# A change to a kernel

A Trainium2 kernel in raw Bass. Each change is traced through the code before it is run; then its result is given, and at the end why.

## The kernel

This version passes the check below. Parts that the changes do not touch are left out, as marked.

~~~python
from contextlib import ExitStack
# ... lines 2 to 7 stand in the diff
ACT = mybir.ActivationFunctionType
AX = mybir.AxisListType
NEG = -1.0e30
EXP_LN = "natural_log_exp_and_others"
def build(nc, t):
    B, N, D = t["x"].shape
    L = t["Wqkv"].shape[0]
    DH = t["q_scale"].shape[1]
    INNER = t["Wo"].shape[1]
    H = INNER // DH
    HC = 16
    DC = D // HC
    FI = t["W2"].shape[1]
    FCH = [(c, min(128, FI - c)) for c in range(0, FI, 128)]
    GB = 4
    NG = B // GB
    HG = 4
    assert D == 128 and N == 128 and H == 16 and DH == 64 and len(FCH) == 3
    with ExitStack() as ctx:
        def sb(name, shape, dt=F32):
            return ctx.enter_context(nc.sbuf_tensor(name, shape, dt))
# ... lines 29 to 38 stand in the diff
        eps = sb("eps", [128, 1])
        identb = sb("identb", [128, 128], BF16)
        maskf = sb("maskf", [128, 128])
        maskb = sb("maskb", [128, HG, 128], BF16)
        rot = sb("rot", [128, 2, 2, DH])
        mean_w = sb("mean_w", [128, 128])
# ... lines 45 to 53 stand in the diff
        lnss = sb("lnss", [128, 32])
        rnorm = sb("rnorm", [128, 32])
# ... lines 56 to 58 left out
        nmax = sb("nmax", [128, 4, HG])
        prob = sb("prob", [128, 2, HG, 128])
# ... lines 61 to 76 stand in the diff
        leni = sb("leni", [1, B], I32)
        lenf = sb("lenf", [1, B])
        mrow = sb("mrow", [1, HG, 128], BF16)
        sT = sb("sT", [128, 2, 128])
# ... lines 81 to 87 stand in the diff
        nself = sb("nself", [128, HC])
        cmax = sb("cmax", [128, HC])
        cnm = sb("cnm", [128, HC])
        dself = sb("dself", [128, HC])
        eself = sb("eself", [128, HC])
        cden = sb("cden", [128, HC])
        crd = sb("crd", [128, HC])
        cnum = sb("cnum", [128, HC, DC])
# ... lines 96 to 102 stand in the diff
        SC = bank[4:6]
        PT = bank[6]
        OB = bank[7]
        ld_const = sem("ld_const")
        ld_cond = sem("ld_cond")
        ld_attn = sem("ld_attn")
        ld_ffn = sem("ld_ffn")
# ... lines 110 to 115 stand in the diff
        rot_done = sem("rot_done")
        ss_done = sem("ss_done")
# ... lines 118 to 134 left out
        oT_done = sem("oT_done")
        wo_done = sem("wo_done")
        resid_done = sem("resid_done")
        sx_done = sem("sx_done")
        mean_done = sem("mean_done")
        xc_done = sem("xc_done")
        xq_done = sem("xq_done")
        var_done = sem("var_done")
        lv_done = sem("lv_done")
        rstd_done = sem("rstd_done")
        xg_done = sem("xg_done")
        xn_done = sem("xn_done")
        up_done = sem("up_done")
        gate_done = sem("gate_done")
        hid_done = sem("hid_done")
        down_done = sem("down_done")
        ffn_done = sem("ffn_done")
# ... lines 152 to 178 left out
        y_load = sem("y_load")
# ... lines 180 to 182 left out
        y_copy = sem("y_copy")
# ... lines 184 to 188 left out
        def _(sp):
            for dst, src in ((ident, "c_ident"), (maskf, "c_mask"), (hsel, "c_hsel")):
                sp.dma_start(dst[:, :], t[src]).then_inc(ld_const, 16)
            sp.dma_start(rot[:, :, :, :], t["c_rot"]).then_inc(ld_const, 16)
            sp.dma_start(iota4[:, :, :], t["c_iota"]).then_inc(ld_const, 16)
            sp.dma_start(leni[:, :], t["seq_len"]).then_inc(ld_cond, 16)
            for i, w in enumerate(("cWq", "cWk", "cWv", "cWo")):
                sp.dma_start(cw[:, i, :], t[w]).then_inc(ld_cond, 16)
            for i, w in enumerate(("cbq", "cbk", "cbv", "cbo", "b_prev", "b_self")):
                sp.dma_start(cb[:, i:i + 1], t[w]).then_inc(ld_cond, 16)
            def load_xin(n):
# ... lines 200 to 213 stand in the diff
            load_ffn(0)
            with sp.Fori(1, B) as n:
# ... lines 216 to 227 stand in the diff
            sp.wait_ge(y_store, NG * 16)
        @block.tensor
# ... lines 230 to 235 stand in the diff
                    pe.wait_ge(c_sT, n)
                nc.tensor.transpose(PJ[0][:, 0:128], xin[:, 0, :], ident[:, :])
                nc.tensor.transpose(PJ[0][:, 128:256], xin[:, 1, :], ident[:, :]).then_inc(c_tx, 1)
            def c_project(n, first):
# ... lines 240 to 242 left out
                mm(PJ[1][:, 0:128], cw[:, 0, :], sbT[:, 1, :])
                mm(PJ[1][:, 128:384], cw[:, 1, :], sbT[:, :, :].rearrange("p a b -> p (a b)")).then_inc(c_qk, 1)
                if not first:
                    pe.wait_ge(c_ve, n * 2)
                mm(TR[0][:, 0:128], sT[:, 0, :], cw[:, 2, :])
                mm(TR[0][:, 128:256], sT[:, 1, :], cw[:, 2, :]).then_inc(c_vp, 1)
            def c_self_scores(n, first):
# ... lines 250 to 252 left out
                mm(TR[1][:, 0:HC], qk_self[:, :], hsel[:, :]).then_inc(c_self, 1)
# ... lines 254 to 261 left out
            def c_probT(m, g, first):
# ... lines 263 to 265 left out
                for k in range(HG):
                    last = nc.tensor.transpose(PT[:, k * 128:(k + 1) * 128], prob[:, g % 2, k, :], ident[:, :])
                last.then_inc(c_ptp, 1)
            def c_av_(m, g, first):
# ... lines 270 to 274 left out
                for k in range(HG):
                    h = HG * g + k
                    last = mm(OB[:, 9 * h:9 * h + 9], probT[:, g % 2, k, :], cv[:, h, :])
                last.then_inc(c_av, 1)
            def c_output(m):
# ... lines 280 to 282 left out
                mm(TR[1][:, 256:384], cw[:, 3, :], attT[:, :]).then_inc(c_wo, 1)
            def c_iteration(n, m, first):
# ... lines 285 to 302 left out
                    c_output(m)
                if n is not None:
# ... lines 305 to 311 stand in the diff
                c_iteration(n, n - 1, False)
            c_iteration(None, B - 1, False)
            def project(it, c, first):
                if c == 0:
                    pe.wait_ge(xs_done, it * 2 + lx)
                if c >= 2:
# ... lines 318 to 324 stand in the diff
                if i >= 2:
                    pe.wait_ge(qkT_done, jt * 4 + i - 1)
                elif i == 0 and prev_out:
                    pe.wait_ge(resid_done, jt - 1)
                for k in range(4):
                    last = nc.tensor.transpose(TR[i % 2][:, k * 128:(k + 1) * 128], uv[:, c, 0, k * 128:(k + 1) * 128], ident[:, :])
                last.then_inc(qkT_psum, 1)
            def scores(jt, g, first):
# ... lines 333 to 335 left out
                mm(SC[g % 2][:, :], identb[:, :], maskb[:, :, :].rearrange("p a b -> p (a b)"), stop=True, group=False)
                for k, h in enumerate(heads(g)):
                    r = slice(64 * (h % 2), 64 * (h % 2) + 64)
                    last = mm(SC[g % 2][:, k * 128:(k + 1) * 128], qT[r, h // 2, :], kT[r, h // 2, :],
                              start=False, stop=True, group=False)
                last.then_inc(score_done, 1)
            def transpose_prob(jt, g, first):
# ... lines 343 to 345 left out
                for k in range(HG):
                    last = nc.tensor.transpose(PT[:, k * 128:(k + 1) * 128], prob[:, g % 2, k, :], ident[:, :])
                last.then_inc(probT_psum, 1)
            def times_v(jt, g, first):
# ... lines 350 to 354 left out
                for k, h in enumerate(heads(g)):
                    last = mm(OB[:, 65 * k:65 * k + 65], probT[:, g % 2, k, :], v[:, h, :])
                last.then_inc(av_done, 1)
            def transpose_o(kt, i, S):
# ... lines 359 to 361 left out
                elif i == 0:
                    pe.wait_ge(resid_done, kt)
                for k in range(4):
                    c = 4 * i + k
                    last = nc.tensor.transpose(TR[i][:, k * 128:(k + 1) * 128],
                                               o[:, 2 * c:2 * c + 2, :].rearrange("p a b -> p (a b)"), ident[:, :])
                last.then_inc(oT_psum, 1)
# ... lines 369 to 375 stand in the diff
                if S:
                    transpose_qk(jt, 0, prev_out)
# ... lines 378 to 384 left out
                if O:
# ... lines 386 to 411 left out
                    transpose_prob(jt, 3, first)
                if O:
# ... lines 414 to 447 stand in the diff
                attention(base + 2, base + 1, base, False, False)
                with pe.Fori(3, B) as n:
                    it = pe.snap(base + n)
# ... lines 451 to 469 stand in the diff
            with pe.Fori(1, NG // 2) as k:
                result(k * 2, 0, False)
                result(k * 2 + 1, 1, False)
        @block.scalar
        def _(act):
            nc.scalar.preload_act_table_set(EXP_LN)
            def c_values(n, first):
# ... lines 477 to 480 left out
                nc.scalar.copy(cv[:, :, 0:DC], TR[0][:, 0:128].rearrange("p (a b) -> p a b", a=HC)).then_inc(c_ve, 1)
                nc.scalar.copy(cvs[:, :, :].rearrange("p a b -> p (a b)"), TR[0][:, 128:256]).then_inc(c_ve, 1)
            def c_exp(m, g, first):
# ... lines 484 to 486 left out
                for k in range(HG):
                    h = HG * g + k
                    last = nc.scalar.activation(prob[:, g % 2, k, :], SC[g % 2][:, k * 128:(k + 1) * 128], ACT.Exp,
                                                bias=cnm[:, h:h + 1])
# ... lines 491 to 506 left out
            def copy_qkT(jt, i):
                act.wait_ge(qkT_psum, jt * 4 + i + 1)
                dst = (qT, kT)[i % 2]
                nc.scalar.copy(dst[:, 4 * (i // 2):4 * (i // 2) + 4, :].rearrange("p a b -> p (a b)"), TR[i % 2][:, :]).then_inc(qkT_done, 1)
            def square(it, c, first):
# ... lines 512 to 514 left out
                nc.scalar.activation(sq[:, c, :], PJ[c % 2][:, :], ACT.Square).then_inc(sq_done, 1)
            def inverse_norms(it):
                act.wait_ge(ssm_done, it + 1)
                nc.scalar.activation(lnss[:, :], ssm[:, :], ACT.Ln).then_inc(ln_done, 1)
                act.wait_ge(ln_done, it + 1)
                nc.scalar.activation(rnorm[:, :], lnss[:, :], ACT.Exp, scale=-0.5).then_inc(rnorm_done, 1)
            def copy_v(it, c, first):
                act.wait_ge(proj_done, it * 6 + c + 1)
                if not first and c == 4:
                    act.wait_ge(av_done, it * 4)
                nc.scalar.copy(v[:, 8 * (c - 4):8 * (c - 4) + 8, 0:DH],
                               PJ[c % 2][:, :].rearrange("p (a b) -> p a b", a=8)).then_inc(v_done, 1)
            def exps(jt, g, first):
# ... lines 528 to 530 left out
                for k in range(HG):
                    last = nc.scalar.activation(prob[:, g % 2, k, :], SC[g % 2][:, k * 128:(k + 1) * 128], ACT.Exp,
                                                bias=nmax[:, g, k:k + 1])
                last.then_inc(prob_done, 1)
            def copy_oT(kt, i, prev_out):
# ... lines 536 to 542 stand in the diff
                    act.wait_ge(av_done, jt * 4 + g - 1)
                nc.scalar.copy(probT[:, g % 2, :, :].rearrange("p a b -> p (a b)"), PT[:, :]).then_inc(probT_done, 1)
            def attention(it, jt, kt, first, prev_out):
                P, S, O = it is not None, jt is not None, kt is not None
# ... lines 547 to 555 left out
                if O:
# ... lines 557 to 576 left out
                if S:
                    copy_probT(jt, 3, first)
# ... lines 579 to 601 stand in the diff
                attention(base, None, None, True, False)
                attention(base + 1, base, None, True, False)
                attention(base + 2, base + 1, base, False, False)
                with act.Fori(3, B) as n:
                    it = act.snap(base + n)
# ... lines 607 to 621 stand in the diff
            nc.vector.memset(v[:, :, DH:DH + 1], 1.0).then_inc(const_dve, 1)
            nc.vector.memset(cv[:, :, DC:DC + 1], 1.0).then_inc(const_dve, 1)
            nc.vector.memset(mean_w[:, :], 1.0 / D).then_inc(const_dve, 1)
            nc.vector.memset(ones_row[:, :], 1.0).then_inc(const_dve, 1)
            dve.wait_ge(ld_const, 80)
            nc.vector.tensor_copy(identb[:, :], ident[:, :]).then_inc(const_dve, 1)
# ... lines 628 to 634 stand in the diff
                    dve.wait_ge(c_vp, n)
                    dve.wait_ge(c_sbT, n)
                nc.vector.tensor_copy(sT[:, :, :].rearrange("p a b -> p (a b)"), PJ[0][:, 0:256]).then_inc(c_sT, 1)
            def c_front_b(n, first):
# ... lines 639 to 643 left out
                nc.vector.tensor_scalar(cq[:, :], PJ[1][:, 0:128], cb[:, 0:1], DC ** -0.5, ALU.add, ALU.mult).then_inc(c_qke, 1)
                nc.vector.tensor_scalar(ck[:, :, :].rearrange("p a b -> p (a b)"), PJ[1][:, 128:384], cb[:, 1:2], None, ALU.add).then_inc(c_qke, 1)
                nc.vector.tensor_scalar(mrow[:, :, :].rearrange("p a b -> p (a b)"), iota4[:, :, :].rearrange("p a b -> p (a b)"),
                                        lenf[:, bass.ds(n, 1)], NEG, ALU.is_ge, ALU.mult).then_inc(c_mrow, 1)
            def c_front_c(n):
                dve.wait_ge(c_self, n + 1)
                nc.vector.tensor_scalar(nself[:, :], TR[1][:, 0:HC], -1.0, None, ALU.mult).then_inc(c_nself, 1)
# ... lines 651 to 666 left out
            def c_back(m):
# ... lines 668 to 682 left out
                nc.vector.tensor_scalar(resid[:, bass.ds(m, 1), 1:1 + N], TR[1][:, 256:384].unsqueeze(1), cb[:, 3:4], None, ALU.add).then_inc(c_out, 1)
# ... lines 684 to 701 left out
            c_iteration(0, None, True)
            c_iteration(1, 0, True)
# ... lines 704 to 712 stand in the diff
                    dve.wait_ge(qkT_psum, it * 4 - 3 + (0, 2, 1, 3)[c])
                q = PJ[c % 2][:, :].rearrange("p (h d) -> p h d", h=8).unsqueeze(1).to_broadcast([128, 2, 8, DH])
                tb = tab[:, c // 2, :, :].unsqueeze(2).to_broadcast([128, 2, 8, DH])
                nc.vector.tensor_tensor(uv[:, c, :, :].rearrange("p a (h d) -> p a h d", h=8), q, tb, ALU.mult).then_inc(rot_done, 1)
            def sum_squares(it, c, first):
                if c == 0 and not first:
                    dve.wait_ge(ssm_done, it)
                nc.vector.tensor_reduce(ss[:, 8 * c:8 * c + 8], sq[:, c, :].rearrange("p (h d) -> p h d", h=8), AX.X, ALU.add).then_inc(ss_done, 1)
# ... lines 721 to 729 left out
            def normalise(jt, g, first):
# ... lines 731 to 737 left out
                nc.vector.tensor_tensor(o[:, h0:h0 + 7:2, :], ov[:, :, 0:DH], rl[:, g, :].unsqueeze(2).to_broadcast([128, HG, DH]),
                                        ALU.mult).then_inc(o_done, 1)
            def add_resid(k, kt):
                dve.wait_ge(wo_done, kt + 1)
                r = resid[:, bass.ds(k, 1), 1:1 + N]
                nc.vector.tensor_tensor(r, TR[0][:, 0:128].unsqueeze(1), r, ALU.add).then_inc(resid_done, 1)
            def attention(n, it, jt, k, kt, first, prev_out):
                P, S, O = it is not None, jt is not None, kt is not None
                if P:
# ... lines 747 to 754 stand in the diff
                    rotate(it, 1, not S)
                if S:
# ... lines 757 to 767 left out
                    sum_squares(it, 3, not S)
                if S:
# ... lines 770 to 812 stand in the diff
                for i in range(2):
# ... lines 814 to 820 stand in the diff
                attention(2, base + 2, base + 1, 0, base, False, False)
                with dve.Fori(3, B) as n:
                    it = dve.snap(base + n)
                    attention(n, it, it - 1, n - 2, it - 2, False, True)
                attention(None, None, base + (B - 1), B - 2, base + (B - 2), False, True)
# ... lines 826 to 842 stand in the diff
                nc.vector.tensor_tensor(y, PJ[p][:, :].rearrange("p (a b) -> p a b", a=GB), y, ALU.add).then_inc(y_done, 1)
            result(0, 0, True)
            result(1, 1, True)
            dve.wait_ge(y_load, 16)
            result_sum(0, 0)
            result_sum(1, 1)
            with dve.Fori(1, NG // 2) as k:
# ... lines 850 to 853 left out
        @block.gpsimd
# ... lines 855 to 860 stand in the diff
                    po.wait_ge(c_qk, n)
                nc.gpsimd.tensor_tensor(sbT[:, :, :], sT[:, :, :], cb[:, 4:6].unsqueeze(2).to_broadcast([128, 2, 128]), ALU.add).then_inc(c_sbT, 1)
            def c_keys(n, first):
                po.wait_ge(c_qke, n * 2 + 2)
                if not first:
                    po.wait_ge(c_self, n)
                nc.gpsimd.tensor_tensor(qk_self[:, :], cq[:, :], ck[:, 1, :], ALU.mult).then_inc(c_prod, 1)
                if not first:
                    po.wait_ge(c_sc, n * 4)
                nc.gpsimd.tensor_tensor(km[:, :, :], ck[:, 0, :].unsqueeze(1).to_broadcast([128, HC, 128]),
                                        hsel[:, :].unsqueeze(2).to_broadcast([128, HC, 128]), ALU.mult).then_inc(c_km, 1)
            c_bias(0, True)
            c_keys(0, True)
            with po.Fori(1, B) as n:
                c_bias(n, False)
                c_keys(n, False)
            def finish_qk(it, first):
                for c in range(4):
                    po.wait_ge(rot_done, it * 4 + c + 1)
                    u = uv[:, c, 0, :].rearrange("p (h s d) -> p h s d", h=8, s=2)
                    w = uv[:, c, 1, :].rearrange("p (h s d) -> p h s d", h=8, s=2)
                    nc.gpsimd.tensor_tensor(u, u, w[:, :, ::-1, :], ALU.add).then_inc(add_done, 1)
                po.wait_ge(rnorm_done, it + 1)
                for c in (0, 2, 1, 3):
# ... lines 885 to 893 stand in the diff
    i, j = np.arange(N)[:, None], np.arange(N)[None, :]
    mask = np.where((j > i) | (i > j + 32), f(NEG), f(0)).astype(f)
    half = np.arange(0, DH, 2, dtype=f)
    inv_freq = (f(1.0) / f(10000.0) ** (half / f(DH))).astype(f)
    tt = np.arange(N, dtype=f)
    freqs = (tt[:, None] * inv_freq[None, :]).astype(f)
    base = (half + f(0.4 * DH)) / f(1.4 * DH)
    power = (tt - N // 2) / f(16)
    scale = (base[None, :] ** power[:, None]).astype(f)
    cos, sin = np.cos(freqs).astype(f), np.sin(freqs).astype(f)
    two = lambda a, b: np.concatenate([a, b], -1)
    rot = np.zeros((N, 2, 2, DH), f)
    rot[:, 0, 0] = two(cos * scale, cos * scale) * f(8)
    rot[:, 0, 1] = two(sin * scale, -sin * scale) * f(8)
    rot[:, 1, 0] = two(cos / scale, cos / scale)
    rot[:, 1, 1] = two(sin / scale, -sin / scale)
    hsel = (np.arange(D)[:, None] // (D // HC) == np.arange(HC)[None, :]).astype(f)
    iota = np.tile(np.arange(N, dtype=f), 4).reshape(1, 4, N)
    return {"c_ident": np.eye(128, dtype=f), "c_mask": mask, "c_rot": rot, "c_hsel": hsel, "c_iota": iota}
def kernel(**inputs):
# ... lines 914 to 928 left out
    L, FI = b1.shape[0], b1.shape[1] // 2
    par = np.zeros((L, 128, 9), b1.dtype)
    for half in range(2):
# ... lines 932 to 944 left out
~~~

## The check

Each version is built for the chip and then run in the instruction-level simulator with its race detector on. The run must end, and the outputs must be finite and agree with the reference within bounds. A version can fail by a data race, a semaphore race, a deadlock, NaN or inf, wrong values, a read of memory that it has not written, or a refusal by the build. The simulator fills memory that was never written with NaN and refuses most reads of bytes that still belong to an earlier tile.

## Change 1, to the kernel above

~~~diff
--- before.py
+++ after.py
@@ -2,6 +2,7 @@
 import concourse.bass as bass
 from concourse import mybir
 F32 = mybir.dt.float32
+F32R = mybir.dt.float32r
 BF16 = mybir.dt.bfloat16
 I32 = mybir.dt.int32
 ALU = mybir.AluOpType
@@ -29,10 +30,13 @@
         def sem(name):
             return ctx.enter_context(nc.semaphore(name))
         resid = sb("resid", [128, B + 1, 1 + N])
-        wqkv = sb("wqkv", [128, 3 * INNER])
-        wo = sb("wo", [128, INNER // 128, D])
-        w1 = sb("w1", [128, 2 * FI])
-        w2 = sb("w2", [128, 3, D])
+        wqkv = sb("wqkv", [128, 2, 3 * INNER], F32R)
+        wo = sb("wo", [128, 2, INNER // 128, D], F32R)
+        w1 = sb("w1", [128, 2, 2 * FI], F32R)
+        w2 = sb("w2", [128, 2, 3, D], F32R)
+        w1_raw = sb("w1_raw", [128, 2 * FI])
+        w2_raw = sb("w2_raw", [128, 3, D])
+        one = sb("one", [128, 1])
         par = sb("par", [128, 9])
         scl = sb("scl", [128, 2, DH])
         ident = sb("ident", [128, 128])
@@ -45,9 +49,15 @@
         hsel = sb("hsel", [128, HC])
         iota4 = sb("iota4", [1, HG, 128])
         ones_row = sb("ones_row", [1, 128], BF16)
-        xs = sb("xs", [128, 128])
-        sq = sb("sq", [128, 4, 512])
-        uv = sb("uv", [128, 4, 2, 512])
+        region = sb("region", [128, 12 * 512])
+        uv = region[:, 0:4096].rearrange("p (c a n) -> p c a n", c=4, a=2)
+        sq = region[:, 4096:6144].rearrange("p (c n) -> p c n", c=4)
+        sx, xc, xq, lv, rstd, xg = (region[:, 1024 * i:1024 * i + 1024].rearrange("p (a n) -> p a n", a=2) for i in range(6))
+        wqkv_raw = region[:, 0:3 * INNER]
+        wo_raw = region[:, 3 * INNER:3 * INNER + 8 * D].rearrange("p (c n) -> p c n", c=8)
+        km = region[:, 4096:6144].rearrange("p (h n) -> p h n", h=HC)
+        xall = region[:, 0:B * D].rearrange("p (b n) -> p b n", b=B)
+        xs = sb("xs", [128, 2, 128], F32R)
         tab = sb("tab", [128, 2, 2, DH])
         ss = sb("ss", [128, 32])
         ssm = sb("ssm", [128, 32])
@@ -61,16 +71,11 @@
         probT = sb("probT", [128, 2, HG, 128])
         rl = sb("rl", [128, 4, HG])
         o = sb("o", [128, H, DH])
-        oT = sb("oT", [128, 8, 128])
-        sx = sb("sx", [128, 2, GB, 128])
-        xc = sb("xc", [128, 2, 512])
-        xq = sb("xq", [128, 2, 512])
-        lv = sb("lv", [128, 2, 512])
-        rstd = sb("rstd", [128, 2, 512])
-        xg = sb("xg", [128, 2, 512])
-        xn = sb("xn", [128, NG, 512])
+        oT = sb("oT", [128, 2, 8, 128], F32R)
+        xn = sb("xn", [128, 2, NG, 512], F32R)
         gate = sb("gate", [128, 3, 512])
-        hid = sb("hid", [128, 3, 512])
+        hid_raw = sb("hid_raw", [128, 3, 512])
+        hid = sb("hid", [128, 2, 2, 3, 512], F32R)
         xin = sb("xin", [128, 2, D])
         cw = sb("cw", [128, 4, D])
         cb = sb("cb", [128, 6])
@@ -81,7 +86,6 @@
         sbT = sb("sbT", [128, 2, 128])
         cq = sb("cq", [128, 128])
         ck = sb("ck", [128, 2, 128])
-        km = sb("km", [128, HC, 128])
         qk_self = sb("qk_self", [128, 128])
         cv = sb("cv", [128, HC, DC + 1])
         cvs = sb("cvs", [128, HC, DC])
@@ -96,7 +100,6 @@
         cnum2 = sb("cnum2", [128, HC, DC])
         att = sb("att", [128, HC, DC])
         attT = sb("attT", [128, 128])
-        xall = xn[:, :, :].rearrange("p g (a b) -> p (g a) b", a=GB)
         bank = [ctx.enter_context(nc.psum_tensor(f"bank{i}", [128, 512], F32)) for i in range(8)]
         PJ = bank[0:2]
         TR = bank[2:4]
@@ -110,6 +113,15 @@
         ld_xin = sem("ld_xin")
         const_dve = sem("const_dve")
         tab_done = sem("tab_done")
+        split_attn = sem("split_attn")
+        split_ffn = sem("split_ffn")
+        split_ffn0 = sem("split_ffn0")
+        split_high = sem("split_high")
+        xsh_done = sem("xsh_done")
+        oTh_done = sem("oTh_done")
+        xnh_done = sem("xnh_done")
+        hid_raw_done = sem("hid_raw_done")
+        hid_high = sem("hid_high")
         xs_done = sem("xs_done")
         proj_done = sem("proj_done")
         sq_done = sem("sq_done")
@@ -200,14 +212,14 @@
                 sp.dma_start(xin[:, 0:1, :], t["x"][bass.ds(n, 1), :, :].rearrange("b t d -> t b d")).then_inc(ld_xin, 16)
                 sp.dma_start(xin[:, 1:2, :], t["fside"][bass.ds(n, 1), :, :].rearrange("b t d -> t b d")).then_inc(ld_xin, 16)
             def load_attn(l):
-                sp.dma_start(wqkv[:, :].unsqueeze(1), t["Wqkv"][bass.ds(l, 1), :, :].rearrange("l p n -> p l n")).then_inc(ld_attn, 16)
-                sp.dma_start(wo[:, :, :], t["Wo"][bass.ds(l, 1), :, :].rearrange("l (c p) n -> p (l c) n", p=128)).then_inc(ld_attn, 16)
+                sp.dma_start(wqkv_raw.unsqueeze(1), t["Wqkv"][bass.ds(l, 1), :, :].rearrange("l p n -> p l n")).then_inc(ld_attn, 16)
+                sp.dma_start(wo_raw, t["Wo"][bass.ds(l, 1), :, :].rearrange("l (c p) n -> p (l c) n", p=128)).then_inc(ld_attn, 16)
                 sp.dma_start(scl[:, 0:1, :], t["q_scale"][bass.ds(l, 1), :].unsqueeze(0).to_broadcast([128, 1, DH])).then_inc(ld_attn, 16)
                 sp.dma_start(scl[:, 1:2, :], t["k_scale"][bass.ds(l, 1), :].unsqueeze(0).to_broadcast([128, 1, DH])).then_inc(ld_attn, 16)
             def load_ffn(l):
-                sp.dma_start(w1[:, :].unsqueeze(1), t["W1"][bass.ds(l, 1), :, :].rearrange("l p n -> p l n")).then_inc(ld_ffn, 16)
-                sp.dma_start(w2[:, 0:2, :], t["W2"][bass.ds(l, 1), 0:256, :].rearrange("l (c p) n -> p (l c) n", p=128)).then_inc(ld_ffn, 16)
-                sp.dma_start(w2[0:FI - 256, 2:3, :], t["W2"][bass.ds(l, 1), 256:FI, :].rearrange("l p n -> p l n")).then_inc(ld_ffn, 16)
+                sp.dma_start(w1_raw[:, :].unsqueeze(1), t["W1"][bass.ds(l, 1), :, :].rearrange("l p n -> p l n")).then_inc(ld_ffn, 16)
+                sp.dma_start(w2_raw[:, 0:2, :], t["W2"][bass.ds(l, 1), 0:256, :].rearrange("l (c p) n -> p (l c) n", p=128)).then_inc(ld_ffn, 16)
+                sp.dma_start(w2_raw[0:FI - 256, 2:3, :], t["W2"][bass.ds(l, 1), 256:FI, :].rearrange("l p n -> p l n")).then_inc(ld_ffn, 16)
                 sp.dma_start(par[:, :].unsqueeze(1), t["par"][bass.ds(l, 1), :, :].rearrange("l p n -> p l n")).then_inc(ld_ffn, 16)
             load_xin(0)
             load_attn(0)
@@ -216,12 +228,12 @@
                 sp.wait_ge(c_tx, n)
                 load_xin(n)
             with sp.Fori(1, L) as l:
-                sp.wait_ge(resid_done, l * B)
+                sp.wait_ge(xn_done, l * NG)
                 load_attn(l)
                 sp.wait_ge(ffn_done, l * NG)
                 load_ffn(l)
             sp.wait_ge(ffn_done, L * NG)
-            sp.dma_start(xall[:, :, :], t["x"].rearrange("b t d -> t b d")).then_inc(y_load, 16)
+            sp.dma_start(xall, t["x"].rearrange("b t d -> t b d")).then_inc(y_load, 16)
             with sp.Fori(0, NG) as k:
                 sp.wait_ge(y_done, k + 1)
                 sp.dma_start(t["out"][bass.ds(k * GB, GB), :, :].rearrange("b t d -> t b d"), xall[:, bass.ds(k * GB, GB), :]).then_inc(y_store, 16)
@@ -230,6 +242,10 @@
         def _(pe):
             def mm(out, lhsT, rhs, start=True, stop=True, group=True):
                 return nc.tensor.matmul(out, lhsT, rhs, start=start, stop=stop, skip_group_check=not group)
+            def mm3(out, lhsT, rhs, start=True, stop=True):
+                mm(out, lhsT(0), rhs(0), start, False)
+                mm(out, lhsT(0), rhs(1), False, False)
+                return mm(out, lhsT(1), rhs(0), False, stop)
             def c_transpose(n, first):
                 pe.wait_ge(ld_xin, n * 32 + 32)
                 if not first:
@@ -305,7 +321,7 @@
                     c_self_scores(n, m is None)
             pe.wait_ge(ld_const, 80)
             pe.wait_ge(ld_cond, 176)
-            pe.wait_ge(const_dve, 9)
+            pe.wait_ge(const_dve, 10)
             c_iteration(0, None, True)
             c_iteration(1, 0, True)
             with pe.Fori(2, B) as n:
@@ -318,7 +334,7 @@
                     pe.wait_ge(rot_done, it * 4 + c - 1)
                 elif not first:
                     pe.wait_ge(v_done, it * 2 - 1 + c)
-                mm(PJ[c % 2][:, :], xs[:, :], wqkv[:, 512 * c:512 * c + 512]).then_inc(proj_done, 1)
+                mm3(PJ[c % 2][:, :], lambda i: xs[:, i, :], lambda i: wqkv[:, i, 512 * c:512 * c + 512]).then_inc(proj_done, 1)
             def transpose_qk(jt, i, prev_out):
                 c = (i % 2) * 2 + i // 2
                 pe.wait_ge(qk_done, jt * 4 + i + 1)
@@ -369,7 +385,7 @@
             def out_project(kt):
                 pe.wait_ge(oT_done, kt * 2 + 2)
                 for c in range(8):
-                    last = mm(TR[0][:, 0:128], wo[:, c, :], oT[:, c, :], start=c == 0, stop=c == 7)
+                    last = mm3(TR[0][:, 0:128], lambda i: wo[:, i, c, :], lambda i: oT[:, i, c, :], c == 0, c == 7)
                 last.then_inc(wo_done, 1)
             def attention(it, jt, kt, first, prev_out):
                 P, S, O = it is not None, jt is not None, kt is not None
@@ -414,34 +430,34 @@
                     out_project(kt)
                 if S:
                     times_v(jt, 3, first)
-            def norm_pair(kt, first):
-                for p in range(2):
-                    pe.wait_ge(sx_done, (kt + p) * 2 + 2)
-                    if not first:
-                        pe.wait_ge(xc_done, kt - 1 + p)
-                    mm(PJ[p][:, :], mean_w[:, :], sx[:, p, :, :].rearrange("p a b -> p (a b)")).then_inc(mean_done, 1)
-                for p in range(2):
-                    pe.wait_ge(xq_done, kt + p + 1)
-                    if not first:
-                        pe.wait_ge(lv_done, kt - 1 + p)
-                    mm(TR[p][:, :], mean_w[:, :], xq[:, p, :]).then_inc(var_done, 1)
-            def ffn_group(k, kt, first):
+            def norm_mean(kt, p, first):
+                pe.wait_ge(sx_done, kt * 2 + 2)
+                if not first:
+                    pe.wait_ge(xc_done, kt - 1)
+                mm(PJ[p][:, :], mean_w[:, :], sx[:, p, :]).then_inc(mean_done, 1)
+            def norm_var(kt, p, first):
+                pe.wait_ge(xq_done, kt + 1)
+                if not first:
+                    pe.wait_ge(lv_done, kt - 1)
+                mm(TR[p][:, :], mean_w[:, :], xq[:, p, :]).then_inc(var_done, 1)
+            def ffn_up(k, kt, first):
                 pe.wait_ge(xn_done, kt + NG if first else kt + 1)
+                x_in = lambda i: xn[:, i, bass.ds(k, 1), :].rearrange("p a b -> p (a b)")
                 for j, (c0, w) in enumerate(FCH):
                     if not first:
-                        pe.wait_ge(hid_done, kt * 3 - 2 + j)
-                    x_in = xn[:, bass.ds(k, 1), :].rearrange("p a b -> p (a b)")
-                    mm(bank[2 * j][0:w, :], w1[:, FI + c0:FI + c0 + w], x_in).then_inc(up_done, 1)
-                    mm(bank[2 * j + 1][0:w, :], w1[:, c0:c0 + w], x_in).then_inc(up_done, 1)
-                if not first:
-                    pe.wait_ge(ffn_done, kt)
+                        pe.wait_ge(hid_raw_done, kt * 3 - 2 + j)
+                    mm3(bank[2 * j][0:w, :], lambda i: w1[:, i, FI + c0:FI + c0 + w], x_in).then_inc(up_done, 1)
+                    mm3(bank[2 * j + 1][0:w, :], lambda i: w1[:, i, c0:c0 + w], x_in).then_inc(up_done, 1)
+            def ffn_down(kt, p, first):
+                if not first:
+                    pe.wait_ge(ffn_done, kt - 1)
                 for j, (c0, w) in enumerate(FCH):
                     pe.wait_ge(hid_done, kt * 3 + 1 + j)
-                    last = mm(bank[6][:, :], w2[0:w, j, :], hid[0:w, j, :], start=j == 0, stop=j == 2)
+                    last = mm3(bank[6 + p][:, :], lambda i: w2[0:w, i, j, :], lambda i: hid[0:w, p, i, j, :], j == 0, j == 2)
                 last.then_inc(down_done, 1)
             with pe.Fori(0, L) as l:
                 lx = pe.snap(l * 2 + 2)
-                pe.wait_ge(ld_attn, l * 64 + 64)
+                pe.wait_ge(split_attn, l * 2 + 2)
                 base = l * B
                 attention(base, None, None, True, False)
                 attention(base + 1, base, None, True, False)
@@ -451,19 +467,40 @@
                     attention(it, it - 1, it - 2, False, True)
                 attention(None, base + (B - 1), base + (B - 2), False, True)
                 attention(None, None, base + (B - 1), False, True)
-                pe.wait_ge(ld_ffn, l * 64 + 64)
-                norm_pair(l * NG, True)
-                with pe.Fori(1, NG // 2) as k:
-                    norm_pair(l * NG + k * 2, False)
-                ffn_group(0, l * NG, True)
-                with pe.Fori(1, NG) as k:
-                    ffn_group(k, l * NG + k, False)
+                k0 = l * NG
+                norm_mean(k0, 0, True)
+                norm_mean(k0 + 1, 1, True)
+                norm_var(k0, 0, True)
+                norm_mean(k0 + 2, 0, False)
+                norm_var(k0 + 1, 1, True)
+                with pe.Fori(1, NG // 2 - 1) as j:
+                    norm_mean(k0 + j * 2 + 1, 1, False)
+                    norm_var(k0 + j * 2, 0, False)
+                    norm_mean(k0 + j * 2 + 2, 0, False)
+                    norm_var(k0 + j * 2 + 1, 1, False)
+                norm_mean(k0 + (NG - 1), 1, False)
+                norm_var(k0 + (NG - 2), 0, False)
+                norm_var(k0 + (NG - 1), 1, False)
+                pe.wait_ge(split_ffn, l * 2 + 2)
+                ffn_up(0, k0, True)
+                ffn_up(1, k0 + 1, False)
+                ffn_down(k0, 0, True)
+                ffn_up(2, k0 + 2, False)
+                ffn_down(k0 + 1, 1, True)
+                with pe.Fori(1, NG // 2 - 1) as j:
+                    for p in range(2):
+                        k = pe.snap(j * 2 + p)
+                        ffn_up(k + 1, k0 + k + 1, False)
+                        ffn_down(k0 + k, p, False)
+                ffn_up(NG - 1, k0 + (NG - 1), False)
+                ffn_down(k0 + (NG - 2), 0, False)
+                ffn_down(k0 + (NG - 1), 1, False)
             def result(k, p, first):
                 pe.wait_ge(y_copy, k + 1)
                 if not first:
                     pe.wait_ge(y_done, k - 1)
                 for i in range(GB):
-                    last = nc.tensor.transpose(PJ[p][:, i * 128:(i + 1) * 128], sx[:, p, i, :], ident[:, :])
+                    last = nc.tensor.transpose(PJ[p][:, i * 128:(i + 1) * 128], gate[:, p, 128 * i:128 * i + 128], ident[:, :])
                 last.then_inc(y_psum, 1)
             result(0, 0, True)
             result(1, 1, True)
@@ -536,7 +573,7 @@
                 act.wait_ge(oT_psum, kt * 2 + i + 1)
                 if prev_out:
                     act.wait_ge(wo_done, kt)
-                nc.scalar.copy(oT[:, 4 * i:4 * i + 4, :].rearrange("p a b -> p (a b)"), TR[i][:, :]).then_inc(oT_done, 1)
+                nc.scalar.copy(oT[:, 0, 4 * i:4 * i + 4, :].rearrange("p a b -> p (a b)"), TR[i][:, :]).then_inc(oTh_done, 1)
             def copy_probT(jt, g, first):
                 act.wait_ge(probT_psum, jt * 4 + g + 1)
                 if g >= 2 or not first:
@@ -579,23 +616,27 @@
                 if P:
                     copy_v(it, 4, not S)
                     copy_v(it, 5, not S)
-            def norm_pair(kt):
-                for p in range(2):
-                    act.wait_ge(xc_done, kt + p + 1)
-                    nc.scalar.activation(xq[:, p, :], xc[:, p, :], ACT.Square).then_inc(xq_done, 1)
-                for p in range(2):
-                    act.wait_ge(var_done, kt + p + 1)
-                    nc.scalar.activation(lv[:, p, :], TR[p][:, :], ACT.Ln, bias=eps[:, :]).then_inc(lv_done, 1)
-                for p in range(2):
-                    act.wait_ge(lv_done, kt + p + 1)
-                    nc.scalar.activation(rstd[:, p, :], lv[:, p, :], ACT.Exp, scale=-0.5).then_inc(rstd_done, 1)
-            def ffn_group(kt, first):
+            def norm_square(kt, p):
+                act.wait_ge(xc_done, kt + 1)
+                nc.scalar.activation(xq[:, p, :], xc[:, p, :], ACT.Square).then_inc(xq_done, 1)
+            def norm_rstd(kt, p):
+                act.wait_ge(var_done, kt + 1)
+                nc.scalar.activation(lv[:, p, :], TR[p][:, :], ACT.Ln, bias=eps[:, :]).then_inc(lv_done, 1)
+                act.wait_ge(lv_done, kt + 1)
+                nc.scalar.activation(rstd[:, p, :], lv[:, p, :], ACT.Exp, scale=-0.5).then_inc(rstd_done, 1)
+            def ffn_gate(kt, first):
                 for j, (c0, w) in enumerate(FCH):
                     act.wait_ge(up_done, kt * 6 + 2 * j + 1)
                     if not first:
-                        act.wait_ge(hid_done, kt * 3 - 2 + j)
+                        act.wait_ge(hid_raw_done, kt * 3 - 2 + j)
                     nc.scalar.activation(gate[0:w, j, :], bank[2 * j][0:w, :], ACT.Gelu,
                                          bias=par[0:w, 3 + j:4 + j]).then_inc(gate_done, 1)
+            def ffn_high(kt, p, two_before):
+                for j, (c0, w) in enumerate(FCH):
+                    act.wait_ge(hid_raw_done, kt * 3 + j + 1)
+                    if two_before:
+                        act.wait_ge(down_done, kt - 1)
+                    nc.scalar.copy(hid[0:w, p, 0, j, :], hid_raw[0:w, j, :]).then_inc(hid_high, 1)
             with act.Fori(0, L) as l:
                 nc.scalar.preload_act_table_set(EXP_LN)
                 base = l * B
@@ -607,15 +648,30 @@
                     attention(it, it - 1, it - 2, False, True)
                 attention(None, base + (B - 1), base + (B - 2), False, True)
                 attention(None, None, base + (B - 1), False, True)
-                with act.Fori(0, NG // 2) as k:
-                    norm_pair(l * NG + k * 2)
+                k0 = l * NG
+                norm_square(k0, 0)
+                norm_square(k0 + 1, 1)
+                norm_rstd(k0, 0)
+                with act.Fori(1, NG // 2) as j:
+                    norm_square(k0 + j * 2, 0)
+                    norm_rstd(k0 + j * 2 - 1, 1)
+                    norm_square(k0 + j * 2 + 1, 1)
+                    norm_rstd(k0 + j * 2, 0)
+                norm_rstd(k0 + (NG - 1), 1)
                 nc.scalar.preload_act_table(ACT.Gelu)
                 act.wait_ge(ld_ffn, l * 64 + 64)
-                ffn_group(l * NG, True)
-                with act.Fori(1, NG) as k:
-                    ffn_group(l * NG + k, False)
+                ffn_gate(k0, True)
+                ffn_high(k0, 0, False)
+                ffn_gate(k0 + 1, False)
+                ffn_high(k0 + 1, 1, False)
+                with act.Fori(1, NG // 2) as j:
+                    for p in range(2):
+                        kt = act.snap(k0 + j * 2 + p)
+                        ffn_gate(kt, False)
+                        ffn_high(kt, p, True)
         @block.vector
         def _(dve):
+            nc.vector.memset(one[:, :], 1.0).then_inc(const_dve, 1)
             nc.vector.memset(eps[:, :], 1e-5).then_inc(const_dve, 1)
             nc.vector.memset(resid[:, 0:B, 0:1], 0.0).then_inc(const_dve, 1)
             nc.vector.memset(resid[:, B:B + 1, :], 0.0).then_inc(const_dve, 1)
@@ -628,7 +684,7 @@
             nc.vector.tensor_copy(maskb[:, :, :], maskf[:, :].unsqueeze(1).to_broadcast([128, HG, 128])).then_inc(const_dve, 1)
             dve.wait_ge(ld_cond, 176)
             nc.vector.tensor_copy(lenf[:, :], leni[:, :]).then_inc(const_dve, 1)
-            dve.wait_ge(const_dve, 10)
+            dve.wait_ge(const_dve, 11)
             def c_front_a(n, first):
                 dve.wait_ge(c_tx, n + 1)
                 if not first:
@@ -704,9 +760,18 @@
             with dve.Fori(2, B) as n:
                 c_iteration(n, n - 1, False)
             c_iteration(None, B - 1, False)
-            def shift_xs(n):
-                nc.vector.tensor_copy(xs[0:64, :].unsqueeze(1), resid[0:64, bass.ds(n, 1), 1:1 + N]).then_inc(xs_done, 1)
-                nc.vector.tensor_copy(xs[64:128, :].unsqueeze(1), resid[64:128, bass.ds(n, 1), 0:N]).then_inc(xs_done, 1)
+            def shift_xs(n, count):
+                for half, off in ((0, 1), (1, 0)):
+                    r = slice(64 * half, 64 * half + 64)
+                    nc.vector.tensor_copy(xs[r, 0:1, :], resid[r, bass.ds(n, 1), off:off + N]).then_inc(xsh_done, 1)
+                for half, off in ((0, 1), (1, 0)):
+                    r = slice(64 * half, 64 * half + 64)
+                    dve.wait_ge(xsh_done, count * 2 + half + 1)
+                    nc.vector.tensor_tensor(xs[r, 1:2, :], resid[r, bass.ds(n, 1), off:off + N], xs[r, 0:1, :], ALU.subtract).then_inc(xs_done, 1)
+            def low_oT(kt, i):
+                dve.wait_ge(oTh_done, kt * 2 + i + 1)
+                nc.vector.tensor_tensor(oT[:, 1, 4 * i:4 * i + 4, :].rearrange("p a b -> p (a b)"), TR[i][:, :],
+                                        oT[:, 0, 4 * i:4 * i + 4, :].rearrange("p a b -> p (a b)"), ALU.subtract).then_inc(oT_done, 1)
             def rotate(it, c, first):
                 dve.wait_ge(sq_done, it * 4 + c + 1)
                 if not first:
@@ -747,8 +812,12 @@
                     rotate(it, 0, not S)
                 if S:
                     group_max(jt, 0)
+                if O:
+                    low_oT(kt, 0)
                 if P:
                     sum_squares(it, 0, not S)
+                if O:
+                    low_oT(kt, 1)
                 if S:
                     group_max(jt, 1)
                 if P:
@@ -770,43 +839,48 @@
                     normalise(jt, 2, first)
                 if P:
                     dve.wait_ge(proj_done, it * 6 + 6)
-                    shift_xs(n + 1)
+                    shift_xs(n + 1, it + lx)
                 if O:
                     add_resid(k, kt)
                 if S:
                     normalise(jt, 3, first)
-            def norm_pair(k, kt, first):
-                for p in range(2):
-                    if not first:
-                        dve.wait_ge(xc_done, kt - 1 + p)
-                        dve.wait_ge(mean_done, kt - 1 + p)
-                    for half, off in ((0, 1), (1, 0)):
-                        r = slice(64 * half, 64 * half + 64)
-                        nc.vector.tensor_copy(sx[r, p, :, :], resid[r, bass.ds((k + p) * GB, GB), off:off + N]).then_inc(sx_done, 1)
-                for p in range(2):
-                    dve.wait_ge(mean_done, kt + p + 1)
-                    dve.wait_ge(sx_done, (kt + p) * 2 + 2)
-                    if not first:
-                        dve.wait_ge(xg_done, kt - 1 + p)
-                    nc.vector.tensor_tensor(xc[:, p, :], sx[:, p, :, :].rearrange("p a b -> p (a b)"), PJ[p][:, :], ALU.subtract).then_inc(xc_done, 1)
-                for p in range(2):
-                    dve.wait_ge(rstd_done, kt + p + 1)
-                    if not first:
-                        dve.wait_ge(xn_done, kt - 1 + p)
-                    nc.vector.scalar_tensor_tensor(out=xg[:, p, :], in0=xc[:, p, :], scalar=par[:, 7:8], in1=rstd[:, p, :],
-                                                   op0=ALU.mult, op1=ALU.mult).then_inc(xg_done, 1)
-                for p in range(2):
-                    dve.wait_ge(xg_done, kt + p + 1)
-                    nc.vector.tensor_scalar(xn[:, bass.ds(k + p, 1), :], xg[:, p:p + 1, :], par[:, 8:9], None, ALU.add).then_inc(xn_done, 1)
-            def ffn_group(k, kt):
+            def norm_center(k, kt, p, first):
+                for half, off in ((0, 1), (1, 0)):
+                    r = slice(64 * half, 64 * half + 64)
+                    nc.vector.tensor_copy(sx[r, p, :].rearrange("p (a b) -> p a b", a=GB), resid[r, bass.ds(k * GB, GB), off:off + N]).then_inc(sx_done, 1)
+            def norm_subtract(kt, p):
+                dve.wait_ge(mean_done, kt + 1)
+                dve.wait_ge(sx_done, kt * 2 + 2)
+                nc.vector.tensor_tensor(xc[:, p, :], sx[:, p, :], PJ[p][:, :], ALU.subtract).then_inc(xc_done, 1)
+            def norm_finish(k, kt, p):
+                dve.wait_ge(rstd_done, kt + 1)
+                nc.vector.scalar_tensor_tensor(out=xg[:, p, :], in0=xc[:, p, :], scalar=par[:, 7:8], in1=rstd[:, p, :],
+                                               op0=ALU.mult, op1=ALU.mult).then_inc(xg_done, 1)
+                dve.wait_ge(xg_done, kt + 1)
+                x = xg[:, p, :].unsqueeze(1)
+                nc.vector.tensor_scalar(xn[:, 0, bass.ds(k, 1), :], x, par[:, 8:9], None, ALU.add).then_inc(xnh_done, 1)
+                dve.wait_ge(xnh_done, kt + 1)
+                nc.vector.scalar_tensor_tensor(out=xn[:, 1, bass.ds(k, 1), :], in0=x, scalar=par[:, 8:9], in1=xn[:, 0, bass.ds(k, 1), :],
+                                               op0=ALU.add, op1=ALU.subtract).then_inc(xn_done, 1)
+            def ffn_hidden(kt, p, first):
                 for j, (c0, w) in enumerate(FCH):
                     dve.wait_ge(up_done, kt * 6 + 2 * j + 2)
                     dve.wait_ge(gate_done, kt * 3 + j + 1)
-                    nc.vector.scalar_tensor_tensor(out=hid[0:w, j, :], in0=bank[2 * j + 1][0:w, :], scalar=par[0:w, j:j + 1],
-                                                   in1=gate[0:w, j, :], op0=ALU.add, op1=ALU.mult).then_inc(hid_done, 1)
+                    if not first:
+                        dve.wait_ge(hid_done, kt * 3 - 2 + j)
+                    nc.vector.scalar_tensor_tensor(out=hid_raw[0:w, j, :], in0=bank[2 * j + 1][0:w, :], scalar=par[0:w, j:j + 1],
+                                                   in1=gate[0:w, j, :], op0=ALU.add, op1=ALU.mult).then_inc(hid_raw_done, 1)
+                    if j:
+                        ffn_low(kt, p, j - 1)
+                ffn_low(kt, p, 2)
+            def ffn_low(kt, p, j):
+                w = FCH[j][1]
+                dve.wait_ge(hid_high, kt * 3 + j + 1)
+                nc.vector.tensor_tensor(hid[0:w, p, 1, j, :], hid_raw[0:w, j, :], hid[0:w, p, 0, j, :], ALU.subtract).then_inc(hid_done, 1)
+            def ffn_resid(k, kt, p):
                 dve.wait_ge(down_done, kt + 1)
                 r = resid[:, bass.ds(k * GB, GB), 1:1 + N]
-                nc.vector.scalar_tensor_tensor(out=r, in0=bank[6][:, :].rearrange("p (a b) -> p a b", a=GB), scalar=par[:, 6:7],
+                nc.vector.scalar_tensor_tensor(out=r, in0=bank[6 + p][:, :].rearrange("p (a b) -> p a b", a=GB), scalar=par[:, 6:7],
                                                in1=r, op0=ALU.add, op1=ALU.add).then_inc(ffn_done, 1)
             with dve.Fori(0, L) as l:
                 dve.wait_ge(ld_attn, l * 64 + 64)
@@ -814,7 +888,8 @@
                     nc.vector.tensor_tensor(tab[:, i, :, :], rot[:, i, :, :], scl[:, i, :].unsqueeze(1).to_broadcast([128, 2, DH]),
                                             ALU.mult).then_inc(tab_done, 1)
                 dve.wait_ge(tab_done, l * 2 + 2)
-                shift_xs(0)
+                shift_xs(0, l * B + l)
+                lx = dve.snap(l + 1)
                 base = l * B
                 attention(0, base, None, None, None, True, False)
                 attention(1, base + 1, base, None, None, True, False)
@@ -826,17 +901,33 @@
                 attention(None, None, None, B - 1, base + (B - 1), False, True)
                 dve.wait_ge(ld_ffn, l * 64 + 64)
                 dve.wait_ge(resid_done, l * B + B)
-                norm_pair(0, l * NG, True)
-                with dve.Fori(1, NG // 2) as k:
-                    norm_pair(k * 2, l * NG + k * 2, False)
-                ffn_group(0, l * NG)
-                with dve.Fori(1, NG) as k:
-                    ffn_group(k, l * NG + k)
+                k0 = l * NG
+                norm_center(0, k0, 0, True)
+                norm_center(1, k0 + 1, 1, True)
+                norm_subtract(k0, 0)
+                norm_subtract(k0 + 1, 1)
+                with dve.Fori(1, NG // 2) as j:
+                    for p in range(2):
+                        k = dve.snap(j * 2 + p)
+                        norm_center(k, k0 + k, p, False)
+                        norm_finish(k - 2, k0 + k - 2, p)
+                        norm_subtract(k0 + k, p)
+                norm_finish(NG - 2, k0 + (NG - 2), 0)
+                norm_finish(NG - 1, k0 + (NG - 1), 1)
+                ffn_hidden(k0, 0, True)
+                ffn_hidden(k0 + 1, 1, False)
+                ffn_resid(0, k0, 0)
+                with dve.Fori(1, NG // 2) as j:
+                    for p in range(2):
+                        k = dve.snap(j * 2 + p)
+                        ffn_hidden(k0 + k, p, False)
+                        ffn_resid(k - 1, k0 + k - 1, 1 - p)
+                ffn_resid(NG - 1, k0 + (NG - 1), 1)
                 dve.wait_ge(ffn_done, l * NG + NG)
             def result(k, p, first):
                 if not first:
                     dve.wait_ge(y_psum, k - 1)
-                nc.vector.tensor_copy(sx[:, p, :, :], resid[:, bass.ds(k * GB, GB), 1:1 + N]).then_inc(y_copy, 1)
+                nc.vector.tensor_copy(gate[:, p, :].rearrange("p (a b) -> p a b", a=GB), resid[:, bass.ds(k * GB, GB), 1:1 + N]).then_inc(y_copy, 1)
             def result_sum(k, p):
                 dve.wait_ge(y_psum, k + 1)
                 y = xall[:, bass.ds(k * GB, GB), :]
@@ -855,6 +946,7 @@
         def _(po):
             po.wait_ge(ld_const, 80)
             po.wait_ge(ld_cond, 176)
+            po.wait_ge(const_dve, 11)
             def c_bias(n, first):
                 po.wait_ge(c_sT, n + 1)
                 if not first:
@@ -885,9 +977,29 @@
                     po.wait_ge(add_done, it * 4 + c + 1)
                     u = uv[:, c, 0, :].rearrange("p (h d) -> p h d", h=8)
                     nc.gpsimd.tensor_tensor(u, u, rnorm[:, 8 * c:8 * c + 8].unsqueeze(2).to_broadcast([128, 8, DH]), ALU.mult).then_inc(qk_done, 1)
-            with po.Fori(0, L) as l:
+            def split(dst, raw, done, before, shape):
+                nc.gpsimd.tensor_tensor(dst(0), raw, shape(one[:, :]), ALU.mult).then_inc(split_high, 1)
+                po.wait_ge(split_high, before + 1)
+                nc.gpsimd.tensor_tensor(dst(1), raw, dst(0), ALU.subtract).then_inc(done, 1)
+            def split_attention(l):
+                po.wait_ge(ld_attn, l * 64 + 64)
+                split(lambda i: wqkv[:, i, :], wqkv_raw, split_attn, l * 5, lambda a: a.to_broadcast([128, 3 * INNER]))
+                split(lambda i: wo[:, i, :, :], wo_raw, split_attn, l * 5 + 1, lambda a: a.unsqueeze(2).to_broadcast([128, 8, D]))
+            def split_feedforward(l):
+                po.wait_ge(ld_ffn, l * 64 + 64)
+                split(lambda i: w1[:, i, :], w1_raw[:, :], split_ffn, l * 5 + 2, lambda a: a.to_broadcast([128, 2 * FI]))
+                split(lambda i: w2[:, i, 0:2, :], w2_raw[:, 0:2, :], split_ffn0, l * 5 + 3, lambda a: a.unsqueeze(2).to_broadcast([128, 2, D]))
+                split(lambda i: w2[0:FI - 256, i, 2, :], w2_raw[0:FI - 256, 2, :], split_ffn, l * 5 + 4,
+                      lambda a: a[0:FI - 256, :].to_broadcast([FI - 256, D]))
+            split_attention(0)
+            with po.Fori(0, L - 1) as l:
                 with po.Fori(0, B) as n:
                     finish_qk(l * B + n, False)
+                split_feedforward(l)
+                split_attention(l + 1)
+            with po.Fori(0, B) as n:
+                finish_qk((L - 1) * B + n, False)
+            split_feedforward(L - 1)
 def _constants(N, DH, HC, D):
     import numpy as np
     f = np.float32
~~~

### Trace

1. The hunks in order.
- F32R dtype is added. `wqkv`, `wo`, `w1`, `w2` gain a high/low axis, with raw copies and `one` beside them.
- `region` [128, 6144] now carries uv, sq, sx, xc, xq, lv, rstd, xg, `wqkv_raw`, `wo_raw`, km and xall. xs, oT, xn and hid are split in two.
- Nine semaphores are added.
- SP loads the raw weights; load_attn waits on xn_done.
- PE: `mm3`, const_dve 10, split waits, a pipelined norm and ffn, and `result` reading gate.
- ACT: copy_oT writes the high half; norm and ffn are restaged, with `ffn_high`.
- DVE: shift_xs, low_oT, norm and ffn pieces, and gate in `result`.
- Pool: const_dve 11 and the weight splits.

2. Space. B and FI are not printed, so no exact total can be formed. Trying B=32 and FI=341, and taking lines 56 to 58 as q, k and v tiles (4096 + 4096 + 4160):
- resid 17028, wqkv 24576, wo 8192, w1 5456, w2 3072, raws 4264, region 24576;
- oT 8192, xn 32768, gate and hid_raw 12288, hid 24576;
- the rest, about 46100.

This comes to about 211100 bytes against about 208 KiB. It fits narrowly under those assumptions, and xall at B*D = 4096 fits in 6144 columns.

3. Region at the start. load_attn(0) fills columns 0 to 4095 while conditioning uses km at 4096 to 6143, which are disjoint. Could sq overwrite km while PE still reads it? `square` waits on a projection, which PE issues after its conditioning matmuls, and the Trainium skill's TensorE page says matmuls complete in program order. Closed.

4. Could uv overwrite the raw weights before they are split? PE waits `split_attn, l * 2 + 2`, which counts the low ops of wqkv and of wo. Both raw reads are therefore over before any proj_done, then sq_done, then rotate. Closed.

5. Region at norm. sx overlays uv. DVE waits `resid_done, l * B + B`, which implies every transpose of uv and every Pool pass. rstd and xg lie over sq, whose readers are earlier DVE reductions in the same chain.
load_attn(l) now waits `xn_done, l * NG`. The last xn low op follows the reads of sx, xc, xq and lv (columns 0 to 4095). wqkv and wo readers also finished before resid_done. Closed.

6. Split counts. `before` runs 0, 1 for attention, 2, 3, 4 for ffn, then 5, 6. Highs are issued in that order, so each wait names its own op. For l=L-1 the ffn starts at (L-1)*5+2, and the preceding attention ended there.
split_ffn counts w1 and the third w2 chunk, so PE waits 2 per layer. split_ffn0 has no waiter: can PE read `w2[:, :, 0:2]` early? Its low op is followed on Pool by the third chunk's high op (waited through split_high) and low op. Each Q7 core takes instructions in FIFO order, and an instruction completes when all eight have finished, so the counted op completes after the uncounted one. Closed by Pool order.

7. xs. shift_xs(0) has index l*B+l and shift n+1 has l*B+n+l+1: consecutive over B+1 calls per layer. For l=1, n=0 the index is B+2, so the waits are 2B+5 and 2B+6. PE waits `it * 2 + lx`, which equals two increments per index. xs is rewritten only after proj_done of all six chunks.

8. oT. ACT copies the high half from TR[i] and posts oTh_done; DVE then reads the same bank, so the two reads are ordered. oT_done now comes from DVE, and out_project waits both. TR[1] is reused by transpose_qk only after resid_done, which follows wo_done. The low half's overwrite follows DVE's earlier `wo_done` wait. PE and ACT placement of transpose_o and copy_oT is in left-out lines; the printed lines show no cycle.

9. Norm, NG=8. PE issues mean 0,1, var 0, mean 2, var 1; j=1: mean 3, var 2, mean 4, var 3; and last mean 7, var 6, var 7. ACT and DVE follow the same order, and norm_mean(2) needs xc 0, available at once.
norm_center no longer waits xc_done and ignores `first`. At k=2 it rewrites sx[0], which sub(0) read. PE's read is closed by sub's `mean_done` wait. The DVE read lies two instructions back on one FIFO queue, with sub(1) between, so it is a write after a read in issue order. For k>=3 the `xg_done` wait of a later op also covers it. xc's rewrite follows xg_done; xg's rewrite follows a later DVE wait. The k=2 spot remains the thinnest ordering.

10. FFN. PE: up0, up1, down0, up2, down1, up3, down2, ..., up7, down6, down7. up1 chunk j waits hid_raw 1+j, freeing banks 2j and 2j+1. down(2) waits ffn_done 1, freeing bank 6.
ACT gate(2) waits hid_raw 4, high(2) waits down_done 1. DVE: hidden0, hidden1, resid0, hidden2. In hidden0 the order stt0, stt1, low0, stt2, low1, low2 needs gates issued before the highs, which ACT does. hid low for group 2 follows resid0's down_done wait. No cycle appears.

11. Result. gate is fully rewritten after ffn_done, before the transposes. xall's load waits ffn_done L*NG, so nothing in region is still used. Banks 0 and 1 had their last readers before ffn_done.

12. Operands. Each mm3 pairs F32R with F32R; every F32R tile is written by an engine op into an F32R view, none by DMA. DVE inputs share start partitions. mm3 starts once and stops once per group. `one` is written first, and Pool waits const_dve 11, one above the old total of 10.

13. Forecast: no certain fault was found. The riskiest new access is norm_center's rewrite of sx[0] at k=2, closed by `mean_done` for PE and by DVE queue order for sub(0). Second are the unwaited split_ffn0 and the narrow space. A pass is expected.

Verdict before the run: it passes the check (chance of passing: 66 in 100).

### Result

The version failed with a data race.

~~~text
RaceCondition: Single-core race (core 0)
WRITE(region) without proper synchronization with prior op READ(region) which is DVE instruction #1718, but this WRITE is only synchronized with DVE instructions through #1717.
Prior Instruction I-3195 : DVE TensorTensor wait:S[sx_done]>=R[DVE_tmp_3192] out=[dt.float32@region_set+1024:[[6144, 128], [1, 512]]] in=[dt.float32@region_set:[[6144, 128], [1, 512]], dt.float32@bank0_set:[[512, 128], [1, 512]]] op=AluOpType.subtract  update:S[xc_done]++1
Current Instruction I-3210 : DVE TensorCopy out=[dt.float32@region_set:[[6144, 64], [1, 512]]] in=[dt.float32@resid_set:R[DVE_tmp_3221][[4257, 64], [129, 4], [1, 128]]]  update:S[sx_done]++1
~~~

## Trying a fix

The message says that a DVE TensorCopy (I-3210), storing 512 columns of `region` from offset 0 on 64 partitions, is not ordered after a TensorTensor read of those columns (I-3195, DVE #1718). DVE is known finished only through #1717. The read is `norm_subtract(k0, 0)`; the write is `norm_center` at `k = 2`, refilling `sx[:, 0, :]`. Step 9 named this spot but closed it by queue order, which does not prove the earlier read finished. The subtract's `mean_done` wait covers PE's read alone. Dropping the old `xc_done` wait set the race off, and leaves `first` unused. The write needs the subtraction of group kt - 2, hence `xc_done` at kt - 1. The wait belongs in `norm_center`, where it covers both slots and every later group.

~~~diff
--- before.py
+++ after.py
@@ -846,4 +846,6 @@
                     normalise(jt, 3, first)
             def norm_center(k, kt, p, first):
+                if not first:
+                    dve.wait_ge(xc_done, kt - 1)
                 for half, off in ((0, 1), (1, 0)):
                     r = slice(64 * half, 64 * half + 64)
~~~

For k = 2 the wait asks for k0 + 1, exactly the increment of `norm_subtract(k0, 0)`; k = 3 asks for k0 + 2, and so on. Each such increment is issued earlier on DVE, so no deadlock arises, and no space is added. The rewrites of xc, xg and hid_raw have their own or later DVE waits. The remaining risk is a fault in the FFN or the weight splits, which the run had not reached, such as the unwaited `split_ffn0`. Chance of passing: 86 in 100.

The patched version passed the check.

The pass confirms that the `xc_done` wait supplies the missing order; the patched version was not run on a chip. It cures the race and gives up no part of the change. From k = 3 on, the later `xg_done` waits already gave that order. The forecast's "weight splits, which the run had not reached" is too wide: `split_attn` was already counted before the norm. The check reported no other fault.

## Why change 1 failed

The deciding rule is the one behind the message: a same-engine rewrite on DVE needs a wait or an explicit drain that proves the earlier read finished. In raw Bass, same-engine waits are often required. Before the rewrite, DVE's last own-engine wait is `dve.wait_ge(sx_done, kt * 2 + 2)` in subtract 1, which proves the fourth copy and nothing later. Before the change, `dve.wait_ge(xc_done, kt - 1 + p)` protected these lines.

On a chip harm is unlikely (inferred, not run): the Trainium skill's PSUM page makes the queue strict FIFO, and its VectorE page reports that one intervening DVE op removes even a stale read-after-write. Here subtract 1 intervenes. It does not measure this write-after-read.

The trace in hindsight. Step 9 took issue order as the ordering that the check accepts, and step 13 repeated the error. The removed `xc_done` wait, the unused `first` argument and the reach of the last `sx_done` wait showed the gap before any run.

Step 9's remark on k>=3 holds: by k=3 `norm_finish` has waited on `xg_done` for an op issued after subtract 1. Its "rewrite" claims for xc and xg also hold, and the patched version passed with no wait added for either.

Step 6 closed the unwaited `split_ffn0` on Pool order, and that step holds. The Trainium skill states both of its premises: each Q7 core is strict FIFO, and an instruction completes only when all eight cores are done. The third chunk's low op is also issued only after `po.wait_ge(split_high, before + 1)` has proved a Pool op later than the uncounted one. The patched version leaves that semaphore as it was and passed the check. Step 2's B=32 agrees with the message's row of 4257 = 33 × 129.

To carry over. When a restaged loop drops a wait on its own engine's semaphore, look at the waits before each buffer rewrite and name the highest own-engine instruction they prove; queue order on DVE does not satisfy this race detector, even with an instruction between.
